# A change to a kernel

A Trainium2 kernel in raw Bass. Each change is traced through the code before it is run; then its result is given, and at the end why.

## The inputs

From the reference program:

~~~python
kernel_name = 'mk_conv_attn_hybrid_d2_conv_nchw384_r4_ec6125'
~~~

The reference program's inputs, by name, type and shape:

~~~text
x: float32 [16, 96, 16, 16]
L0_conv_weight_coord: float32 [1, 4, 2]
L0_conv_radius: float32 [1, 4, 1, 1]
L0_conv_weights: float32 [1, 96, 4]
L1_attn_w_attn: float32 [96, 288]
L1_attn_w_proj: float32 [96, 96]
L1_ffn_W1: float32 [384, 96]
L1_ffn_b1: float32 [384]
L1_ffn_W2: float32 [96, 384]
L1_ffn_b2: float32 [96]
~~~

## The kernel

This version passes the check below. Parts that the changes do not touch are left out, as marked.

~~~python
from contextlib import ExitStack
import numpy as np
import concourse.bass as bass
from concourse import mybir
F32 = mybir.dt.float32
BF16 = mybir.dt.bfloat16
ALU = mybir.AluOpType
ACT = mybir.ActivationFunctionType
AX = mybir.AxisListType
ds = bass.ds
P = 128
B, C, SIDE = 16, 96, 16
T = SIDE * SIDE
NT = T // P
HEADS = 6
HD = C // HEADS
KSIZE = 11
POINTS = 4
PAIRS = B // 2
HID = 4 * C
HC = HID // P
QGROUPS = 5
GB = B // QGROUPS
GT = GB * T
HALF = GT // 2
GN_GROUP = 3
W1_ROWS = HID // QGROUPS
W2_ROWS = C // QGROUPS
GN_EPS, LN_EPS, Q_EPS, QB = 1e-5, 1e-5, 1e-5, 128.0
NEG = -1e30
SLOTS = [(0, 0), (0, 1), (0, 2), (1, 0), (1, 1), (2, 0)]
KROWS = len(SLOTS) * HD
LN2_COLS = [slice(0, (QGROUPS - 1) * GB * NT), slice((QGROUPS - 1) * GB * NT, QGROUPS * GB * NT)]
RING = 4
def shape_constants():
# ... lines 36 to 49 left out
    lay = lambda t: np.tile(t.reshape(NT, P, 1, HD), (1, 1, 2 * HEADS, 1)).transpose(1, 0, 2, 3).reshape(P, -1)
# ... lines 51 to 55 left out
N_GRID = SIDE + NT * SIDE
N_ROPE = NT * 2 * C
O_COS, O_SIN, O_SAME = N_GRID, N_GRID + N_ROPE, N_GRID + 2 * N_ROPE
N_CONST = O_SAME + C
def build(nc, x, weight_coord, radius, conv_w, w_attn, w_proj, w1, b1, w2, b2, const, out):
    x_v = x.rearrange("b c h w -> c b (h w)")
    out_v = out.rearrange("b c h w -> c b (h w)")
    with ExitStack() as ctx:
        def sb(name, shape, dt=F32):
            return ctx.enter_context(nc.sbuf_tensor(name, shape, dt))
        def sem(name):
            return ctx.enter_context(nc.semaphore(name))
        x_ring = sb("x_ring", [C, 2, 2, T])
        xn_ring = sb("xn_ring", [C, 2, 2, T])
        tok = sb("tok", [P, B, NT, C])
# ... lines 71 to 79 left out
        ident = sb("ident", [P, P])
# ... lines 81 to 83 left out
        ones = sb("ones", [P, P])
# ... lines 85 to 105 left out
        stack = sb("stack", [P, RING, HEADS, 2, T], BF16)
        x_all = stack[0:C, :, :, :, :].rearrange("p r h s n -> p (r h s n)").bitcast(F32)[:, 0:B * T]
        x_all = x_all.rearrange("c (b n) -> c b n", b=B)
        v_ring = sb("v_ring", [P, 2, NT, HEADS, 2 * HD])
        pt_ring = sb("pt_ring", [P, 2, HEADS, T + P])
        nmax = sb("nmax", [P, 2, HEADS * NT])
        nmax_t = sb("nmax_t", [HEADS * NT, 2, P], BF16)
        o_ring = sb("o_ring", [C, 2, 2 * T])
        rsum = sb("rsum", [P, NT * HEADS])
        o_norm = sb("o_norm", [P, NT, C])
        ot_ring = sb("ot_ring", [C, 2, T])
        ln2_st = sb("ln2_st", [P, B * NT, 6])
# ... lines 118 to 122 left out
        w1_b = sb("w1_b", [C, HID])
        w2_in = sb("w2_in", [C, HID])
        w2_b = sb("w2_b", [P, HC, C])
        w_sum = sb("w_sum", [P, 2, QGROUPS])
        w_mean = sb("w_mean", [P, 2, QGROUPS])
# ... lines 128 to 145 left out
        bank = ctx.enter_context(nc.psum_tensor("bank", [P, 8, 512], F32))
# ... lines 147 to 152 left out
        s_setup = sem("s_setup")
        s_id16 = sem("s_id16")
        s_vones = sem("s_vones")
# ... lines 156 to 168 left out
        s_wsum = sem("s_wsum")
        s_wps = sem("s_wps")
        s_wmean = sem("s_wmean")
        s_wcen = sem("s_wcen")
        s_wsign = sem("s_wsign")
        s_wready = sem("s_wready")
        s_xn = sem("s_xn")
        s_xnt = sem("s_xnt")
        s_xs = sem("s_xs")
        s_cv = sem("s_cv")
        s_tok = sem("s_tok")
# ... lines 180 to 185 left out
        s_lt = sem("s_lt")
        s_qkv = sem("s_qkv")
        s_qk = sem("s_qk")
        s_vc = sem("s_vc")
# ... lines 190 to 194 left out
        s_rest = sem("s_rest")
# ... lines 196 to 198 left out
        s_mrow = [sem(f"s_mrow{i}") for i in range(RING)]
        s_sq = sem("s_sq")
        s_max = sem("s_max")
        s_mt = sem("s_mt")
        s_mtc = sem("s_mtc")
# ... lines 204 to 212 left out
        s_ont = sem("s_ont")
        s_ontc = sem("s_ontc")
        s_proj = sem("s_proj")
        s_res = sem("s_res")
        s_l2st = sem("s_l2st")
# ... lines 218 to 244 left out
        block = ctx.enter_context(nc.Block())
        def wait(eng, semaphore, count):
            if isinstance(count, int) and count <= 0:
                return
            eng.wait_ge(semaphore, count)
        def wait_apart(eng, semaphore, count):
            if not isinstance(count, int):
                eng.compute_val(count)
            eng.wait_ge(s_ident, 1)
            wait(eng, semaphore, count)
        def run(eng, step, first, unroll, laps, last):
            for n in range(first):
                step(0, n)
            with eng.Fori(0, laps) as i:
                for u in range(unroll):
                    step(i, first + u)
            for n in range(first + unroll * laps, last):
                step(0, n)
        A = dict(first=3, unroll=2, laps=2, last=PAIRS + 3)
        BB = dict(first=2, unroll=RING, laps=3, last=B + 1)
        C_STEPS = QGROUPS + 2
        @block.sync
        def _(sp):
            sp.dma_start(cst[:], const).then_inc(s_small, 16)
            sp.dma_start(x_all[:, 0:4, :], x_v[:, 0:4, :]).then_inc(s_xall[0], 16)
            sp.dma_start(x_all[:, 8:12, :], x_v[:, 8:12, :]).then_inc(s_xall[2], 16)
            for k in range(2):
                sp.dma_start(x_ring[:, k, :, :], x_v[:, 2 * k:2 * k + 2, :]).then_inc(s_xr[k], 16)
            sp.dma_start(wa[:], w_attn).then_inc(s_weights, 16)
            sp.dma_start(wp[:], w_proj).then_inc(s_weights, 16)
            def load_x(i, n0):
                wait(sp, s_cv, n0 - 1 + 2 * i)
                b = 2 * n0 + 4 * i
                sp.dma_start(x_ring[:, n0 % 2, :, :], x_v[:, ds(b, 2), :]).then_inc(s_xr[n0 % 2], 16)
            with sp.Fori(0, PAIRS // 2 - 1) as i:
                for u in range(2):
                    load_x(i, 2 + u)
            sp.wait_ge(s_xn, PAIRS)
            def stack_image(i, n0):
                b, slot = n0 + RING * i, n0 % RING
                wait_apart(sp, s_p0, b + 1)
                wait(sp, s_p1, b + 1)
                wait(sp, s_p2, b + 1)
                wait(sp, s_sk, 3 * (b - RING + 1))
                for r, (kp, qp) in enumerate(SLOTS):
                    q_part = parts[0:C, ds((b * 6 + qp) * T, T)]
                    src = bass.AP(q_part.tensor, q_part.offset, [q_part.ap[0], [(3 + kp - qp) * T, 2], [1, T]])
                    dst = stack[r * HD:(r + 1) * HD, slot, :, :, :].rearrange("d h s n -> d (h s n)")
                    sp.dma_start(dst, src).then_inc(s_stack[slot], 16)
            def max_row(i, n0):
                b, slot = n0 + RING * i, n0 % RING
                wait(sp, s_mtc, b + 1)
                for t in range(NT):
                    dst = stack[KROWS:KROWS + 1, slot, :, 0, t * P:(t + 1) * P]
                    sp.dma_start(dst, nmax_t[t * HEADS:(t + 1) * HEADS, n0 % 2, :]).then_inc(s_mrow[slot], 16)
            for n in range(3):
                stack_image(0, n)
            max_row(0, 0)
            def step_b(i, n0):
                if n0 + 1 < B:
                    max_row(i, n0 + 1)
                if n0 + 3 < B:
                    stack_image(i, n0 + 3)
            run(sp, step_b, first=1, unroll=RING, laps=3, last=B + 1)
            for g in range(QGROUPS):
                sp.wait_ge(s_out, g + 1)
                sp.dma_start(out_v[:, g * GB:(g + 1) * GB, :],
                             out_ring[:, g % 2, :].rearrange("c (b n) -> c b n", b=GB)).then_inc(s_store[g % 2], 16)
            sp.wait_ge(s_out, QGROUPS + 1)
            sp.dma_start(out_v[:, B - 1, :], out_ring[:, 1, 0:T]).then_inc(s_store[1], 16)
            sp.wait_ge(s_store[0], 16 * 3)
            sp.wait_ge(s_store[1], 16 * 3)
        @block.gpsimd
        def _(pool):
# ... lines 319 to 348 left out
            def third(i, n0, u):
                b = 2 * (n0 + 2 * i) + u
                wait(pool, s_p1, b + 1)
                nc.gpsimd.tensor_tensor(parts_v[:, ds(2 * b, 2), 2, :], rest_ring[:, u], parts_v[:, ds(2 * b, 2), 1, :],
                                        ALU.subtract).then_inc(s_p2, 1)
            def step_a(i, n0):
                if 1 <= n0 <= PAIRS:
                    wait(pool, s_lnvar, n0 + 2 * i)
                    nc.gpsimd.tensor_tensor(ln_rstd[:, (n0 - 1) % 2, :], ln_var[:, (n0 - 1) % 2, :], mhalf[:, 0:4],
                                            ALU.pow).then_inc(s_lnrstd, 1)
                if 2 <= n0 <= PAIRS + 1:
                    rope(i, n0 - 2, 0)
                if n0 >= 3:
                    third(i, n0 - 3, 1)
                if 2 <= n0 <= PAIRS + 1:
                    rope(i, n0 - 2, 1)
                    third(i, n0 - 2, 0)
            run(pool, step_a, **A)
            def step_b(i, n0):
                if n0 >= B:
                    return
                for hp in range(3):
                    wait_apart(pool, s_exp, 3 * (n0 + RING * i) + hp + 1)
                    v = pt_ring[:, n0 % 2, 2 * hp:2 * hp + 2, 0:2 * P]
                    nc.gpsimd.affine_select(out=v, in_=v, compare_op=ALU.is_ge, fill=0.0, base=0,
                                            pattern=[[0, 2], [0, 2], [1, P]], channel_multiplier=-1).then_inc(s_sel, 1)
            run(pool, step_b, **BB)
            def second_rstd(k):
                cols = LN2_COLS[k]
                pool.wait_ge(s_l2var, k + 1)
                nc.gpsimd.tensor_tensor(ln2_rstd[:, cols], ln2_var[:, cols], mhalf[:, cols],
                                        ALU.pow).then_inc(s_l2rstd, 1)
            def second_norm(g):
                pool.wait_ge(s_l2rstd, 1 if g < QGROUPS - 1 else 2)
                wait(pool, s_x2t, 2 * (g - 1))
                cols = slice(GB * NT * g, GB * NT * (g + 1))
                t_g = tok[:, GB * g:GB * (g + 1), :, :].rearrange("p b t c -> p (b t) c")
                nc.gpsimd.tensor_tensor(x2_ring[:, g % 2], t_g, ln2_mean[:, cols].unsqueeze(2).broadcast_to(
                    [P, GB * NT, C]), ALU.subtract).then_inc(s_x2m, 1)
                pool.wait_ge(s_x2m, g + 1)
                nc.gpsimd.tensor_tensor(x2_ring[:, g % 2], x2_ring[:, g % 2], ln2_rstd[:, cols].unsqueeze(
                    2).broadcast_to([P, GB * NT, C]), ALU.mult).then_inc(s_x2, 1)
# ... lines 391 to 407 left out
        def _(act):
# ... lines 409 to 426 left out
            def step_a(i, n0):
                j = n0 + 2 * i
                def qkv_out(q, u):
                    b = 2 * q + u
                    wait(act, s_qkv, b + 1)
                    wait(act, s_rope, b - 1)
                    nc.scalar.copy(qk_ring[:, u, :].rearrange("p (t c) -> p t c", t=NT),
                                   bank[:, 5:7, 0:2 * C]).then_inc(s_qk, 1)
                    nc.scalar.copy(v_all[:, ds(b, 1), :, :].rearrange("p o t c -> p (o t) c"),
                                   bank[:, 5:7, 2 * C:3 * C]).then_inc(s_vc, 1)
                def first_parts(u):
                    b = 2 * (j - 2) + u
                    wait(act, s_qkt, b + 1)
                    nc.scalar.copy(parts_v[:, ds(2 * b, 2), 0, :], bank[0:C, 7, :].rearrange("c (s n) -> c s n", s=2)).then_inc(s_p0, 1)
                if 2 <= n0 <= PAIRS + 1:
                    qkv_out(j - 2, 1)
                    first_parts(0)
                if 1 <= n0 <= PAIRS:
                    wait(act, s_xlt, j)
                    wait(act, s_qkv, 2 * j - 4)
                    nc.scalar.copy(lt_ring[:, (n0 - 1) % 2, :], bank[0:C, 4, :]).then_inc(s_lt, 1)
                if n0 < PAIRS:
                    act.wait_ge(s_cv, j + 1)
                    nc.scalar.copy(tok[:, ds(2 * j, 2), :, :],
                                   bank[:, 2 + n0 % 2, 0:NT * 2 * C].rearrange("p (t b c) -> p b t c", t=NT, b=2)
                                   ).then_inc(s_tok, 1)
                if 2 <= n0 <= PAIRS + 1:
                    first_parts(1)
                if 1 <= n0 <= PAIRS:
                    qkv_out(j - 1, 0)
            run(act, step_a, **A)
            act.wait_ge(s_wcen, 2)
            nc.scalar.activation(w1_b[:, 0:QGROUPS * W1_ROWS], w1_b[:, 0:QGROUPS * W1_ROWS], ACT.Sign)
            nc.scalar.activation(w2_b[:, :, 0:QGROUPS * W2_ROWS], w2_b[:, :, 0:QGROUPS * W2_ROWS],
                                 ACT.Sign).then_inc(s_wsign, 1)
            def max_out(i, n0):
                b = n0 + RING * i
                wait(act, s_mt, b + 1)
                prev = (n0 - 2) % RING
                wait(act, s_mrow[prev], 16 * NT * ((n0 - 2) // RING + i + 1))
                nc.scalar.copy(nmax_t[:, n0 % 2, :], bank[0:HEADS * NT, 5, 3 * P:4 * P]).then_inc(s_mtc, 1)
            max_out(0, 0)
            def step_b(i, n0):
                b = n0 + RING * i
                s = n0 % 2
                if n0 + 1 < B:
                    max_out(i, n0 + 1)
                def exps(hp):
                    act.wait_ge(s_sk, 3 * b + hp + 1)
                    wait(act, s_pv, b - 1)
                    nc.scalar.activation(pt_ring[:, s, 2 * hp:2 * hp + 2, :], bank[:, 3:5, 0:T + P], ACT.Exp,
                                         scale=float(HD) ** -0.5).then_inc(s_exp, 1)
                if n0 < B:
                    exps(0)
                    nc.scalar.copy(v_ring[:, s, :, :, 0:HD].rearrange("p t h d -> p (t h) d"),
                                   v_all[:, ds(b, 1), :, :].rearrange("p o t (h d) -> p (o t h) d", d=HD)
                                   ).then_inc(s_v, 1)
                if n0 >= 1:
                    wait(act, s_pv, b)
                    wait(act, s_otr, b - 2)
                    nc.scalar.copy(o_ring[:, 1 - s, :], bank[0:C, 7, :]).then_inc(s_o, 1)
                if n0 < B:
                    exps(1)
                    exps(2)
                if n0 >= 1:
                    wait(act, s_ont, b)
                    wait(act, s_proj, b - 2)
                    nc.scalar.copy(ot_ring[:, 1 - s, :], bank[0:C, 6, 0:T]).then_inc(s_ontc, 1)
            act.wait_ge(s_vones, 1)
            run(act, step_b, **BB)
            def channel_major(g):
                for half in range(2):
                    act.wait_ge(s_x2t, 2 * g + half + 1)
                    wait(act, s_f1, 2 * HC * (g - 1))
                    nc.scalar.copy(x2t_ring[:, g % 2, half * HALF:(half + 1) * HALF],
                                   bank[0:C, half, 0:HALF]).then_inc(s_x2c, 1)
            def hidden(g, r):
                act.wait_ge(s_f1, 2 * HC * g + r + 1)
                wait(act, s_h, 2 * (g - 1))
                nc.scalar.activation(y1_ring[:, g % 2, r * HALF:(r + 1) * HALF], bank[:, 2 + r % 2, 0:HALF],
                                     ACT.Identity, bias=b1_s[:, r % HC:r % HC + 1]).then_inc(s_y1, 1)
            def gelu(g, half):
                act.wait_ge(s_clip1, 2 * g + half + 1)
                wait(act, s_f2, 2 * (g - 1))
                cols = slice(half * HC * HALF, (half + 1) * HC * HALF)
                nc.scalar.activation(h_ring[:, g % 2, cols], y1_ring[:, g % 2, cols], ACT.Gelu,
                                     scale=lim1[:, g % 2, 0:1]).then_inc(s_h, 1)
            def output(g):
                for half in range(2):
                    act.wait_ge(s_f2, 2 * g + half + 1)
                    wait(act, s_out, g - 1)
                    nc.scalar.activation(y2_ring[:, g % 2, half * HALF:(half + 1) * HALF],
                                         bank[0:C, 4 + half, 0:HALF], ACT.Identity, bias=b2_s[:, 0:1]).then_inc(s_y2, 1)
# ... lines 520 to 532 left out
        def _(dve):
# ... lines 534 to 589 left out
            def weigh(i, n0):
                j, s = n0 + 2 * i, n0 % 2
                dve.wait_ge(s_xnt, j + 1)
                wait(dve, s_cv, j - 1)
                src = bank[:, s, 0:NT * 2 * C].rearrange("p (k c) -> p k c", c=C)
                for p in range(POINTS):
                    w = cw_bc[:, :, p].unsqueeze(1).broadcast_to([P, NT * 2, C])
                    last = nc.vector.tensor_tensor(xs_ring[:, s, p].rearrange("p t b c -> p (t b) c"), src, w, ALU.mult)
                last.then_inc(s_xs, 1)
# ... lines 599 to 607 left out
            def cosines(i, n0, u):
                b = 2 * (n0 + 2 * i) + u
                dve.wait_ge(s_qk, b + 1)
                wait(dve, s_rope, b - 1)
                nc.vector.tensor_tensor(rc_ring[:, u, :], qk_ring[:, u, :], cst[:, O_COS:O_COS + N_ROPE],
                                        ALU.mult).then_inc(s_rcos, 1)
            def second_parts(i, n0, u):
                b = 2 * (n0 + 2 * i) + u
                dve.wait_ge(s_p0, b + 1)
                wait(dve, s_p2, b - 1)
                nc.vector.tensor_tensor(rest_ring[:, u], bank[0:C, 7, :].rearrange("c (s n) -> c s n", s=2),
                                        parts_v[:, ds(2 * b, 2), 0, :], ALU.subtract).then_inc(s_rest, 1)
                dve.wait_ge(s_rest, b + 1)
                nc.vector.tensor_copy(parts_v[:, ds(2 * b, 2), 1, :], rest_ring[:, u]).then_inc(s_p1, 1)
            def step_a(i, n0):
                j = n0 + 2 * i
                if n0 + 1 < PAIRS:
                    normalise(i, n0 + 1)
                if 1 <= n0 <= PAIRS:
                    s = (n0 - 1) % 2
                    wait_apart(dve, s_tok, j)
                    for t in range(4):
                        nc.vector.bn_stats(ln_st[:, s, t, :], tok[:, ds(2 * (j - 1) + t // 2, 1), t % 2, :]
                                           .rearrange("p o c -> p (o c)")).then_inc(s_lnst, 1)
                    wait_apart(dve, s_lnst, 4 * j)
                    for t in range(4):
                        last = nc.vector.bn_aggr(ln_mv[:, s, t, :], ln_st[:, s, t, :])
                    last.then_inc(s_lnmv, 1)
                    dve.wait_ge(s_lnmv, j)
                    nc.vector.tensor_scalar(ln_var[:, s, :], ln_mv[:, s, :, 1], LN_EPS, None,
                                            ALU.add).then_inc(s_lnvar, 1)
                if 2 <= n0 <= PAIRS + 1:
                    cosines(i, n0 - 2, 0)
                if n0 >= 3:
                    second_parts(i, n0 - 3, 1)
                if 1 <= n0 <= PAIRS:
                    s = (n0 - 1) % 2
                    dve.wait_ge(s_lnrstd, j)
                    wait(dve, s_xlt, j - 2)
                    for t in range(4):
                        last = nc.vector.tensor_scalar(
                            xl_ring[:, s, t, :], tok[:, ds(2 * (j - 1) + t // 2, 1), t % 2, :].rearrange(
                                "p o c -> p (o c)"), ln_mv[:, s, t, 0:1], ln_rstd[:, s, t:t + 1],
                            ALU.subtract, ALU.mult)
                    last.then_inc(s_xl, 1)
                if 2 <= n0 <= PAIRS + 1:
                    cosines(i, n0 - 2, 1)
                if n0 + 1 < PAIRS:
                    weigh(i, n0 + 1)
                if 2 <= n0 <= PAIRS + 1:
                    second_parts(i, n0 - 2, 0)
            run(dve, step_a, **A)
            dve.wait_ge(s_wps, 1)
            nc.vector.tensor_scalar(w_mean[0:C, 0, :], bank[0:C, 7, 0:QGROUPS], 1.0 / (W1_ROWS * C), None, ALU.mult)
            nc.vector.tensor_scalar(w_mean[:, 1, :], bank[:, 7, QGROUPS:2 * QGROUPS], 1.0 / (W2_ROWS * HID), None,
                                    ALU.mult).then_inc(s_wmean, 1)
            dve.wait_ge(s_wmean, 1)
            v1 = w1_b[:, 0:QGROUPS * W1_ROWS].rearrange("c (g r) -> c g r", g=QGROUPS)
            nc.vector.tensor_tensor(v1, v1, w_mean[0:C, 0, :].unsqueeze(2).broadcast_to([C, QGROUPS, W1_ROWS]),
                                    ALU.subtract).then_inc(s_wcen, 1)
            for k in range(HC):
                v2 = w2_b[:, k, 0:QGROUPS * W2_ROWS].rearrange("p (g r) -> p g r", g=QGROUPS)
                last = nc.vector.tensor_tensor(
                    v2, v2, w_mean[:, 1, :].unsqueeze(2).broadcast_to([P, QGROUPS, W2_ROWS]), ALU.subtract)
            last.then_inc(s_wcen, 1)
            nc.vector.memset(w1_b[:, QGROUPS * W1_ROWS:HID], 0.0)
            nc.vector.memset(w2_b[:, :, QGROUPS * W2_ROWS:C], 0.0).then_inc(s_wready, 1)
            def maxima(i, n0, h):
                b = n0 + RING * i
                dve.wait_ge(s_sq, HEADS * b + h + 1)
                if h == 0:
                    wait(dve, s_mt, b - 1)
                for t in range(NT):
                    first = t * P
                    last = nc.vector.tensor_reduce(nmax[:, n0 % 2, HEADS * t + h:HEADS * t + h + 1],
                                                   bank[:, h % 3, first:first + (t + 1) * P],
                                                   op=ALU.max, axis=AX.X, negate=True)
                last.then_inc(s_max, 1)
            for n in range(2):
                for h in range(HEADS):
                    maxima(0, n, h)
            def second_stats(k):
                cols = LN2_COLS[k]
                even, odd = ln2_st[:, cols, 1], ln2_st[:, cols, 4]
                dve.wait_ge(s_l2st, cols.stop // NT)
                nc.vector.tensor_tensor(ln2_mean[:, cols], even, odd, ALU.add)
                nc.vector.tensor_tensor(ln2_tmp[:, 0, cols], even, odd, ALU.subtract)
                nc.vector.tensor_tensor(ln2_tmp[:, 1, cols], ln2_st[:, cols, 2], ln2_st[:, cols, 5],
                                        ALU.add).then_inc(s_l2mv, 1)
                dve.wait_ge(s_l2mv, 2 * k + 1)
                nc.vector.tensor_scalar(ln2_mean[:, cols], ln2_mean[:, cols], 0.5, None, ALU.mult)
                nc.vector.tensor_scalar(ln2_tmp[:, 1, cols], ln2_tmp[:, 1, cols], 1.0 / C, LN_EPS, ALU.mult, ALU.add)
                nc.vector.scalar_tensor_tensor(ln2_tmp[:, 2, cols], ln2_tmp[:, 0, cols], 0.25, ln2_tmp[:, 0, cols],
                                               ALU.mult, ALU.mult).then_inc(s_l2mv, 1)
                dve.wait_ge(s_l2mv, 2 * k + 2)
                nc.vector.tensor_tensor(ln2_var[:, cols], ln2_tmp[:, 1, cols], ln2_tmp[:, 2, cols],
                                        ALU.add).then_inc(s_l2var, 1)
            def step_b(i, n0):
                b = n0 + RING * i
                if n0 == B:
                    second_stats(0)
                if n0 + 2 < B:
                    for h in range(4):
                        maxima(i, n0 + 2, h)
                if n0 >= 1:
                    dve.wait_ge(s_otr, b)
                    o = bank[:, 5, 0:4 * C].rearrange("p (n k) -> p n k", k=2 * HD)
                    nc.vector.reciprocal(rsum[:], o[:, :, HD]).then_inc(s_rsum, 1)
                    dve.wait_ge(s_rsum, b)
                    wait(dve, s_ont, b - 1)
                    nc.vector.tensor_tensor(o_norm[:].rearrange("p t (h d) -> p (t h) d", d=HD), o[:, :, 0:HD],
                                            rsum[:].unsqueeze(2).broadcast_to([P, NT * HEADS, HD]),
                                            ALU.mult).then_inc(s_on, 1)
                if n0 + 2 < B:
                    for h in range(4, HEADS):
                        maxima(i, n0 + 2, h)
                if n0 >= 1:
                    dve.wait_ge(s_proj, b)
                    t_b = tok[:, ds(b - 1, 1), :, :].rearrange("p o t c -> p (o t) c")
                    nc.vector.tensor_tensor(t_b, bank[:, 6, T:T + NT * C].rearrange("p (t c) -> p t c", t=NT), t_b,
                                            ALU.add).then_inc(s_res, 1)
                    wait_apart(dve, s_res, b)
                    for t in range(NT):
                        last = nc.vector.bn_stats(
                            ln2_st[:, ds(2 * (b - 1) + t, 1), :].rearrange("p o k -> p (o k)"),
                            tok[:, ds(b - 1, 1), t, :].rearrange("p o c -> p (o c)"))
                    last.then_inc(s_l2st, 1)
            run(dve, step_b, **BB)
            second_stats(1)
            def bounds(gmax, lim, signal, count):
                nc.vector.tensor_scalar(gmax[:, 2:3], gmax[:, 1:2], Q_EPS, None, ALU.add).then_inc(signal[0], 1)
                dve.wait_ge(signal[0], 3 * count - 2)
                nc.vector.reciprocal(gmax[:, 3:4], gmax[:, 2:3]).then_inc(signal[0], 1)
                top = (QB - Q_EPS) / QB
                nc.vector.tensor_scalar(lim[:, 1:2], gmax[:, 2:3], top, None, ALU.mult)
                nc.vector.tensor_scalar(lim[:, 2:3], gmax[:, 2:3], -top, None, ALU.mult).then_inc(signal[0], 1)
                dve.wait_ge(signal[0], 3 * count)
                nc.vector.tensor_scalar(lim[:, 0:1], gmax[:, 3:4], QB, None, ALU.mult).then_inc(signal[1], 1)
            def largest_hidden(g, r):
                dve.wait_ge(s_y1, 2 * HC * g + r + 1)
                return nc.vector.tensor_reduce(amax1[:, r:r + 1], y1_ring[:, g % 2, r * HALF:(r + 1) * HALF],
                                               op=ALU.max, axis=AX.X, apply_absolute_value=True)
# ... lines 750 to 796 left out
        def _(pe):
# ... lines 798 to 833 left out
            def transpose_qk(i, n0, u):
                b = 2 * (n0 + 2 * i) + u
                pe.wait_ge(s_rope, b + 1)
                wait(pe, s_rest, b)
                for side in range(2):
                    for t in range(NT):
                        last = nc.tensor.transpose(bank[0:C, 7, side * T + t * P:side * T + (t + 1) * P],
                                                   qr_ring[:, u, (2 * t + side) * C:(2 * t + side + 1) * C], ident[:])
                last.then_inc(s_qkt, 1)
            def project_qkv(i, n0, u):
                b = 2 * (n0 + 2 * i) + u
                wait(pe, s_qk, b)
                wait(pe, s_vc, b)
                for t in range(NT):
                    last = nc.tensor.matmul(bank[:, 5 + t, 0:3 * C],
                                            lt_ring[:, n0 % 2, (2 * u + t) * P:(2 * u + t + 1) * P], wa[:],
                                            start=True, stop=True)
                last.then_inc(s_qkv, 1)
# ... lines 852 to 854 left out
            def step_a(i, n0):
                j = n0 + 2 * i
                if n0 < PAIRS:
                    pe.wait_ge(s_xr[n0 % 2], 16 * (n0 // 2 + i + 1))
                    pe.wait_ge(s_xs, j + 1)
                    wait(pe, s_tok, j - 1)
                    convolve(i, n0, 0, 0)
                if n0 + 1 < PAIRS:
                    transpose_pair(i, n0 + 1)
                if 2 <= n0 <= PAIRS + 1:
                    project_qkv(i, n0 - 2, 1)
                if n0 < PAIRS:
                    convolve(i, n0, 0, 1)
                    convolve(i, n0, 1, 0)
                if 2 <= n0 <= PAIRS + 1:
                    transpose_qk(i, n0 - 2, 0)
                if 1 <= n0 <= PAIRS:
                    pe.wait_ge(s_xl, j)
                    wait(pe, s_lt, j - 1)
                    for t in range(4):
                        last = nc.tensor.transpose(bank[0:C, 4, t * P:(t + 1) * P], xl_ring[:, (n0 - 1) % 2, t, :],
                                                   ident[:])
                    last.then_inc(s_xlt, 1)
                if n0 < PAIRS:
                    convolve(i, n0, 1, 1).then_inc(s_cv, 1)
                if 2 <= n0 <= PAIRS + 1:
                    transpose_qk(i, n0 - 2, 1)
                if 1 <= n0 <= PAIRS:
                    pe.wait_ge(s_lt, j)
                    project_qkv(i, n0 - 1, 0)
            run(pe, step_a, **A)
            pe.wait_ge(s_rest, B)
            pe.wait_ge(s_tok, PAIRS)
            pe.wait_ge(s_id16, 1)
            pe.wait_ge(s_vones, 1)
            pe.wait_ge(s_setup, 1)
            pe.wait_ge(s_wsum, 2)
            nc.tensor.matmul(bank[0:C, 7, 0:QGROUPS], ones[0:C, 0:C], w_sum[0:C, 0, :], start=True, stop=True)
            nc.tensor.matmul(bank[:, 7, QGROUPS:2 * QGROUPS], ones[:], w_sum[:, 1, :], start=True,
                             stop=True).then_inc(s_wps, 1)
            def scores_q(i, n0, h):
                b, slot = n0 + RING * i, n0 % RING
                if h == 0:
                    pe.wait_ge(s_stack[slot], 16 * len(SLOTS) * (n0 // RING + i + 1))
                wait(pe, s_max, HEADS * b + h - 2)
                for t in range(NT):
                    first, size = t * P, (t + 1) * P
                    nc.tensor.matmul(bank[:, h % 3, first:first + size],
                                     stack[0:KROWS, slot, h, 0, t * P:(t + 1) * P],
                                     stack[0:KROWS, slot, h, 1, 0:size], start=True, stop=False)
                    last = nc.tensor.matmul(bank[:, h % 3, first + t * P:first + size], ident16[:], mask16[:],
                                            start=False, stop=True)
                last.then_inc(s_sq, 1)
            def scores_k(i, n0, hp):
                b, slot = n0 + RING * i, n0 % RING
                if hp == 0:
                    pe.wait_ge(s_mrow[slot], 16 * NT * (n0 // RING + i + 1))
                wait(pe, s_exp, 3 * b + hp)
                for e in range(2):
                    h = 2 * hp + e
                    nc.tensor.matmul(bank[:, 3 + e, P:P + T], stack[0:KROWS + 1, slot, h, 1, 0:P],
                                     stack[0:KROWS + 1, slot, h, 0, :], start=True, stop=True)
                    last = nc.tensor.matmul(bank[:, 3 + e, 0:P], stack[0:KROWS + 1, slot, h, 1, P:T],
                                            stack[0:KROWS + 1, slot, h, 0, P:T], start=True, stop=True)
                last.then_inc(s_sk, 1)
            def transpose_max(i, n0):
                b = n0 + RING * i
                pe.wait_ge(s_max, HEADS * (b + 1))
                wait(pe, s_mtc, b)
                wait(pe, s_on, b - 2)
                nc.tensor.transpose(bank[0:HEADS * NT, 5, 3 * P:4 * P], nmax[:, n0 % 2, :], ident[:]).then_inc(s_mt, 1)
            def weighted_values(i, n0):
                b, s = n0 + RING * i, n0 % 2
                pe.wait_ge(s_sel, 3 * (b + 1))
                pe.wait_ge(s_v, b + 1)
                wait(pe, s_o, b)
                for g in range(2):
                    for t in range(NT):
                        for e in range(3):
                            h = 3 * g + e
                            rows = slice(2 * HD * e, 2 * HD * (e + 1))
                            w = v_ring[:, s, t, h, :]
                            if t == 0:
                                nc.tensor.matmul(bank[rows, 7, g * T:(g + 1) * T], w, pt_ring[:, s, h, P:P + T],
                                                 start=True, stop=False)
                            else:
                                last = nc.tensor.matmul(bank[rows, 7, g * T + P:(g + 1) * T], w,
                                                        pt_ring[:, s, h, 0:P], start=False, stop=True)
                last.then_inc(s_pv, 1)
            def transpose_o(i, n0):
                b, s = n0 + RING * i, n0 % 2
                pe.wait_ge(s_o, b + 1)
                wait(pe, s_mtc, b + 3 if n0 + 2 < B else B)
                wait(pe, s_on, b)
                for t in range(NT):
                    for g in range(2):
                        k = 2 * t + g
                        last = nc.tensor.transpose(bank[:, 5, k * C:(k + 1) * C],
                                                   o_ring[:, s, g * T + t * P:g * T + (t + 1) * P], ident[0:C, 0:C])
                last.then_inc(s_otr, 1)
            def transpose_norm(i, n0):
                b = n0 + RING * i
                pe.wait_ge(s_on, b + 1)
                wait(pe, s_res, b)
                for t in range(NT):
                    last = nc.tensor.transpose(bank[0:C, 6, t * P:(t + 1) * P], o_norm[:, t, :], ident[:])
                last.then_inc(s_ont, 1)
            def project_out(i, n0):
                b, s = n0 + RING * i, n0 % 2
                pe.wait_ge(s_ontc, b + 1)
                for t in range(NT):
                    last = nc.tensor.matmul(bank[:, 6, T + t * C:T + (t + 1) * C], ot_ring[:, s, t * P:(t + 1) * P],
                                            wp[:], start=True, stop=True)
                last.then_inc(s_proj, 1)
            for n in range(2):
                for h in range(HEADS):
                    scores_q(0, n, h)
            transpose_max(0, 0)
            pe.wait_ge(s_wmean, 1)
            def step_b(i, n0):
                if n0 + 1 < B:
                    transpose_max(i, n0 + 1)
                for hp in range(3):
                    if n0 < B:
                        scores_k(i, n0, hp)
                    if n0 + 2 < B:
                        for h in (2 * hp, 2 * hp + 1):
                            scores_q(i, n0 + 2, h)
                    if n0 >= 1 and hp == 0:
                        weighted_values(i, n0 - 1)
                    if n0 >= 1 and hp == 1:
                        transpose_o(i, n0 - 1)
                if n0 >= 1:
                    transpose_norm(i, n0 - 1)
                    project_out(i, n0 - 1)
            run(pe, step_b, **BB)
            pe.wait_ge(s_res, B)
            pe.wait_ge(s_wsign, 1)
            pe.wait_ge(s_wready, 1)
            def transpose_x2(g):
                pe.wait_ge(s_x2, g + 1)
                for half in range(2):
                    wait(pe, s_x2c, 2 * (g - 1) + half + 1)
                    for t in range(3):
                        last = nc.tensor.transpose(bank[0:C, half, t * P:(t + 1) * P], x2_ring[:, g % 2, 3 * half + t, :],
                                                   ident[:])
                    last.then_inc(s_x2t, 1)
            def first_product(g, r):
                half, k = r // HC, r % HC
                pe.wait_ge(s_x2c, 2 * g + half + 1)
                wait(pe, s_y1, 2 * HC * g + r - 1)
                nc.tensor.matmul(bank[:, 2 + r % 2, 0:HALF], w1_b[:, k * P:(k + 1) * P],
                                 x2t_ring[:, g % 2, half * HALF:(half + 1) * HALF],
                                 start=True, stop=True).then_inc(s_f1, 1)
            def second_product(g, half):
                pe.wait_ge(s_h, 2 * g + half + 1)
                wait(pe, s_y2, 2 * (g - 1) + half + 1)
                for k in range(HC):
                    r = half * HC + k
                    last = nc.tensor.matmul(bank[0:C, 4 + half, 0:HALF], w2_b[:, k, :],
                                            h_ring[:, g % 2, r * HALF:(r + 1) * HALF],
                                            start=(k == 0), stop=(k == HC - 1))
                last.then_inc(s_f2, 1)
            def residual(g):
                wait(pe, s_out, g)
                for half in range(2):
                    for t in range(3):
                        k = 3 * half + t
                        last = nc.tensor.transpose(bank[0:C, 6 + half, t * P:(t + 1) * P],
                                                   tok[:, GB * g + k // NT, k % NT, :], ident[:])
                last.then_inc(s_t2t, 1)
# ... lines 1026 to 1044 left out
_INS = ["x", "L0_conv_weight_coord", "L0_conv_radius", "L0_conv_weights", "L1_attn_w_attn", "L1_attn_w_proj",
        "L1_ffn_W1", "L1_ffn_b1", "L1_ffn_W2", "L1_ffn_b2"]
def kernel(**inputs):
# ... lines 1048 to 1053 left out
    for name in _INS:
        a = _np.ascontiguousarray(inputs[name])
        arrays[f"in_{name}"] = a
        args.append(nc.dram_tensor(f"in_{name}", a.shape, _mybir.dt.from_np(a.dtype), kind="ExternalInput").ap())
    table = shape_constants()
    arrays["in_const"] = table
    args.append(nc.dram_tensor("in_const", table.shape, _mybir.dt.float32, kind="ExternalInput").ap())
    args.append(nc.dram_tensor("out_0", (B, C, SIDE, SIDE), _mybir.dt.float32, kind="ExternalOutput").ap())
# ... lines 1062 to 1065 left out
~~~

## The check

Each version is built for the chip and then run in the instruction-level simulator with its race detector on. The run must end, and the outputs must be finite and agree with the reference within bounds. A version can fail by a data race, a semaphore race, a deadlock, NaN or inf, wrong values, a read of memory that it has not written, or a refusal by the build. The simulator fills memory that was never written with NaN and refuses most reads of bytes that still belong to an earlier tile. The race detector takes semaphore waits and drains, with what follows from them, as order. Queue order serves between TensorE's matmuls and transposes, except in the row-tile case below; on another engine it does not order a compute instruction's write after an earlier compute instruction's read, whatever the distance. It also counts as data races, when nothing orders them, two engines on one PSUM bank and 32-partition quadrant, reads included; two matmuls from different row tiles of one tiling mode into one bank and quadrant; and two Pool instructions in which different Q7 cores both read or both write the same 16 partitions, the cores being counted from each operand's start partition. A wait on an engine's compute instruction covers its earlier compute instructions. Most reads of SBUF or PSUM bytes last written under another tensor's name are refused, padding included.

## Change 1, to the kernel above

~~~diff
--- before.py
+++ after.py
@@ -108,8 +108,8 @@
         x_all = x_all.rearrange("c (b n) -> c b n", b=B)
         v_ring = sb("v_ring", [P, 2, NT, HEADS, 2 * HD])
         pt_ring = sb("pt_ring", [P, 2, HEADS, T + P])
-        nmax = sb("nmax", [P, 2, HEADS * NT])
-        nmax_t = sb("nmax_t", [HEADS * NT, 2, P], BF16)
+        nmax = sb("nmax", [P, 2, NT * HEADS])
+        nmax_t = sb("nmax_t", [NT * HEADS, 2, P], BF16)
         o_ring = sb("o_ring", [C, 2, 2 * T])
         rsum = sb("rsum", [P, NT * HEADS])
         o_norm = sb("o_norm", [P, NT, C])
@@ -252,16 +252,16 @@
                 eng.compute_val(count)
             eng.wait_ge(s_ident, 1)
             wait(eng, semaphore, count)
-        def run(eng, step, first, unroll, laps, last):
-            for n in range(first):
+        def run(eng, step, first, unroll, laps, last, start=0):
+            for n in range(start, first):
                 step(0, n)
             with eng.Fori(0, laps) as i:
                 for u in range(unroll):
                     step(i, first + u)
             for n in range(first + unroll * laps, last):
                 step(0, n)
-        A = dict(first=3, unroll=2, laps=2, last=PAIRS + 3)
-        BB = dict(first=2, unroll=RING, laps=3, last=B + 1)
+        A = dict(first=3, unroll=2, laps=2, last=PAIRS)
+        BB = dict(start=2, first=2, unroll=RING, laps=3, last=B + 2)
         C_STEPS = QGROUPS + 2
         @block.sync
         def _(sp):
@@ -291,21 +291,11 @@
                     src = bass.AP(q_part.tensor, q_part.offset, [q_part.ap[0], [(3 + kp - qp) * T, 2], [1, T]])
                     dst = stack[r * HD:(r + 1) * HD, slot, :, :, :].rearrange("d h s n -> d (h s n)")
                     sp.dma_start(dst, src).then_inc(s_stack[slot], 16)
-            def max_row(i, n0):
-                b, slot = n0 + RING * i, n0 % RING
-                wait(sp, s_mtc, b + 1)
-                for t in range(NT):
-                    dst = stack[KROWS:KROWS + 1, slot, :, 0, t * P:(t + 1) * P]
-                    sp.dma_start(dst, nmax_t[t * HEADS:(t + 1) * HEADS, n0 % 2, :]).then_inc(s_mrow[slot], 16)
-            for n in range(3):
+            for n in range(RING):
                 stack_image(0, n)
-            max_row(0, 0)
-            def step_b(i, n0):
-                if n0 + 1 < B:
-                    max_row(i, n0 + 1)
-                if n0 + 3 < B:
-                    stack_image(i, n0 + 3)
-            run(sp, step_b, first=1, unroll=RING, laps=3, last=B + 1)
+            with sp.Fori(0, B // RING - 1) as i:
+                for n in range(RING):
+                    stack_image(i, RING + n)
             for g in range(QGROUPS):
                 sp.wait_ge(s_out, g + 1)
                 sp.dma_start(out_v[:, g * GB:(g + 1) * GB, :],
@@ -372,6 +362,10 @@
                     v = pt_ring[:, n0 % 2, 2 * hp:2 * hp + 2, 0:2 * P]
                     nc.gpsimd.affine_select(out=v, in_=v, compare_op=ALU.is_ge, fill=0.0, base=0,
                                             pattern=[[0, 2], [0, 2], [1, P]], channel_multiplier=-1).then_inc(s_sel, 1)
+            for n in range(3):
+                step_a(0, PAIRS + n)
+                if n:
+                    step_b(0, n - 1)
             run(pool, step_b, **BB)
             def second_rstd(k):
                 cols = LN2_COLS[k]
@@ -455,20 +449,23 @@
                 if 1 <= n0 <= PAIRS:
                     qkv_out(j - 1, 0)
             run(act, step_a, **A)
-            act.wait_ge(s_wcen, 2)
-            nc.scalar.activation(w1_b[:, 0:QGROUPS * W1_ROWS], w1_b[:, 0:QGROUPS * W1_ROWS], ACT.Sign)
-            nc.scalar.activation(w2_b[:, :, 0:QGROUPS * W2_ROWS], w2_b[:, :, 0:QGROUPS * W2_ROWS],
-                                 ACT.Sign).then_inc(s_wsign, 1)
             def max_out(i, n0):
                 b = n0 + RING * i
                 wait(act, s_mt, b + 1)
                 prev = (n0 - 2) % RING
                 wait(act, s_mrow[prev], 16 * NT * ((n0 - 2) // RING + i + 1))
-                nc.scalar.copy(nmax_t[:, n0 % 2, :], bank[0:HEADS * NT, 5, 3 * P:4 * P]).then_inc(s_mtc, 1)
-            max_out(0, 0)
+                nc.scalar.copy(nmax_t[:, n0 % 2, :], bank[0:NT * HEADS, 5, 3 * P:4 * P]).then_inc(s_mtc, 1)
+                act.wait_ge(s_mtc, b + 1)
+                for t in range(NT):
+                    act.dma_start(stack[KROWS:KROWS + 1, n0 % RING, :, 0, t * P:(t + 1) * P],
+                                  nmax_t[t * HEADS:(t + 1) * HEADS, n0 % 2, :]).then_inc(s_mrow[n0 % RING], 16)
             def step_b(i, n0):
                 b = n0 + RING * i
                 s = n0 % 2
+                if n0 >= 2:
+                    wait(act, s_ont, b - 1)
+                    wait(act, s_proj, b - 2)
+                    nc.scalar.copy(ot_ring[:, s, :], bank[0:C, 6, 0:T]).then_inc(s_ontc, 1)
                 if n0 + 1 < B:
                     max_out(i, n0 + 1)
                 def exps(hp):
@@ -481,18 +478,23 @@
                     nc.scalar.copy(v_ring[:, s, :, :, 0:HD].rearrange("p t h d -> p (t h) d"),
                                    v_all[:, ds(b, 1), :, :].rearrange("p o t (h d) -> p (o t h) d", d=HD)
                                    ).then_inc(s_v, 1)
-                if n0 >= 1:
+                if 1 <= n0 <= B:
                     wait(act, s_pv, b)
                     wait(act, s_otr, b - 2)
                     nc.scalar.copy(o_ring[:, 1 - s, :], bank[0:C, 7, :]).then_inc(s_o, 1)
                 if n0 < B:
                     exps(1)
                     exps(2)
-                if n0 >= 1:
-                    wait(act, s_ont, b)
-                    wait(act, s_proj, b - 2)
-                    nc.scalar.copy(ot_ring[:, 1 - s, :], bank[0:C, 6, 0:T]).then_inc(s_ontc, 1)
             act.wait_ge(s_vones, 1)
+            step_a(0, PAIRS)
+            act.wait_ge(s_wcen, 2)
+            nc.scalar.activation(w1_b[:, 0:QGROUPS * W1_ROWS], w1_b[:, 0:QGROUPS * W1_ROWS], ACT.Sign)
+            nc.scalar.activation(w2_b[:, :, 0:QGROUPS * W2_ROWS], w2_b[:, :, 0:QGROUPS * W2_ROWS],
+                                 ACT.Sign).then_inc(s_wsign, 1)
+            max_out(0, 0)
+            for n in range(2):
+                step_a(0, PAIRS + 1 + n)
+                step_b(0, n)
             run(act, step_b, **BB)
             def channel_major(g):
                 for half in range(2):
@@ -657,21 +659,6 @@
                 if 2 <= n0 <= PAIRS + 1:
                     second_parts(i, n0 - 2, 0)
             run(dve, step_a, **A)
-            dve.wait_ge(s_wps, 1)
-            nc.vector.tensor_scalar(w_mean[0:C, 0, :], bank[0:C, 7, 0:QGROUPS], 1.0 / (W1_ROWS * C), None, ALU.mult)
-            nc.vector.tensor_scalar(w_mean[:, 1, :], bank[:, 7, QGROUPS:2 * QGROUPS], 1.0 / (W2_ROWS * HID), None,
-                                    ALU.mult).then_inc(s_wmean, 1)
-            dve.wait_ge(s_wmean, 1)
-            v1 = w1_b[:, 0:QGROUPS * W1_ROWS].rearrange("c (g r) -> c g r", g=QGROUPS)
-            nc.vector.tensor_tensor(v1, v1, w_mean[0:C, 0, :].unsqueeze(2).broadcast_to([C, QGROUPS, W1_ROWS]),
-                                    ALU.subtract).then_inc(s_wcen, 1)
-            for k in range(HC):
-                v2 = w2_b[:, k, 0:QGROUPS * W2_ROWS].rearrange("p (g r) -> p g r", g=QGROUPS)
-                last = nc.vector.tensor_tensor(
-                    v2, v2, w_mean[:, 1, :].unsqueeze(2).broadcast_to([P, QGROUPS, W2_ROWS]), ALU.subtract)
-            last.then_inc(s_wcen, 1)
-            nc.vector.memset(w1_b[:, QGROUPS * W1_ROWS:HID], 0.0)
-            nc.vector.memset(w2_b[:, :, QGROUPS * W2_ROWS:C], 0.0).then_inc(s_wready, 1)
             def maxima(i, n0, h):
                 b = n0 + RING * i
                 dve.wait_ge(s_sq, HEADS * b + h + 1)
@@ -683,9 +670,6 @@
                                                    bank[:, h % 3, first:first + (t + 1) * P],
                                                    op=ALU.max, axis=AX.X, negate=True)
                 last.then_inc(s_max, 1)
-            for n in range(2):
-                for h in range(HEADS):
-                    maxima(0, n, h)
             def second_stats(k):
                 cols = LN2_COLS[k]
                 even, odd = ln2_st[:, cols, 1], ln2_st[:, cols, 4]
@@ -707,31 +691,60 @@
                 if n0 == B:
                     second_stats(0)
                 if n0 + 2 < B:
-                    for h in range(4):
+                    for h in range(2):
                         maxima(i, n0 + 2, h)
-                if n0 >= 1:
+                if n0 >= 2:
+                    dve.wait_ge(s_proj, b - 1)
+                    t_b = tok[:, ds(b - 2, 1), :, :].rearrange("p o t c -> p (o t) c")
+                    nc.vector.tensor_tensor(t_b, bank[:, 6, T:T + NT * C].rearrange("p (t c) -> p t c", t=NT), t_b,
+                                            ALU.add).then_inc(s_res, 1)
+                if n0 + 2 < B:
+                    for h in range(2, 4):
+                        maxima(i, n0 + 2, h)
+                if n0 >= 2:
+                    wait_apart(dve, s_res, b - 1)
+                    for t in range(NT):
+                        last = nc.vector.bn_stats(
+                            ln2_st[:, ds(2 * (b - 2) + t, 1), :].rearrange("p o k -> p (o k)"),
+                            tok[:, ds(b - 2, 1), t, :].rearrange("p o c -> p (o c)"))
+                    last.then_inc(s_l2st, 1)
+                if 1 <= n0 <= B:
                     dve.wait_ge(s_otr, b)
                     o = bank[:, 5, 0:4 * C].rearrange("p (n k) -> p n k", k=2 * HD)
                     nc.vector.reciprocal(rsum[:], o[:, :, HD]).then_inc(s_rsum, 1)
+                if n0 + 2 < B:
+                    maxima(i, n0 + 2, 4)
+                if 1 <= n0 <= B:
                     dve.wait_ge(s_rsum, b)
                     wait(dve, s_ont, b - 1)
                     nc.vector.tensor_tensor(o_norm[:].rearrange("p t (h d) -> p (t h) d", d=HD), o[:, :, 0:HD],
                                             rsum[:].unsqueeze(2).broadcast_to([P, NT * HEADS, HD]),
                                             ALU.mult).then_inc(s_on, 1)
                 if n0 + 2 < B:
-                    for h in range(4, HEADS):
-                        maxima(i, n0 + 2, h)
-                if n0 >= 1:
-                    dve.wait_ge(s_proj, b)
-                    t_b = tok[:, ds(b - 1, 1), :, :].rearrange("p o t c -> p (o t) c")
-                    nc.vector.tensor_tensor(t_b, bank[:, 6, T:T + NT * C].rearrange("p (t c) -> p t c", t=NT), t_b,
-                                            ALU.add).then_inc(s_res, 1)
-                    wait_apart(dve, s_res, b)
-                    for t in range(NT):
-                        last = nc.vector.bn_stats(
-                            ln2_st[:, ds(2 * (b - 1) + t, 1), :].rearrange("p o k -> p (o k)"),
-                            tok[:, ds(b - 1, 1), t, :].rearrange("p o c -> p (o c)"))
-                    last.then_inc(s_l2st, 1)
+                    maxima(i, n0 + 2, 5)
+            step_a(0, PAIRS)
+            for n in range(2):
+                for h in range(HEADS):
+                    maxima(0, n, h)
+            step_a(0, PAIRS + 1)
+            dve.wait_ge(s_wps, 1)
+            nc.vector.tensor_scalar(w_mean[0:C, 0, :], bank[0:C, 3, 0:QGROUPS], 1.0 / (W1_ROWS * C), None, ALU.mult)
+            nc.vector.tensor_scalar(w_mean[:, 1, :], bank[:, 3, QGROUPS:2 * QGROUPS], 1.0 / (W2_ROWS * HID), None,
+                                    ALU.mult).then_inc(s_wmean, 1)
+            dve.wait_ge(s_wmean, 1)
+            v1 = w1_b[:, 0:QGROUPS * W1_ROWS].rearrange("c (g r) -> c g r", g=QGROUPS)
+            nc.vector.tensor_tensor(v1, v1, w_mean[0:C, 0, :].unsqueeze(2).broadcast_to([C, QGROUPS, W1_ROWS]),
+                                    ALU.subtract).then_inc(s_wcen, 1)
+            for k in range(HC):
+                v2 = w2_b[:, k, 0:QGROUPS * W2_ROWS].rearrange("p (g r) -> p g r", g=QGROUPS)
+                last = nc.vector.tensor_tensor(
+                    v2, v2, w_mean[:, 1, :].unsqueeze(2).broadcast_to([P, QGROUPS, W2_ROWS]), ALU.subtract)
+            last.then_inc(s_wcen, 1)
+            nc.vector.memset(w1_b[:, QGROUPS * W1_ROWS:HID], 0.0)
+            nc.vector.memset(w2_b[:, :, QGROUPS * W2_ROWS:C], 0.0).then_inc(s_wready, 1)
+            step_b(0, 0)
+            step_a(0, PAIRS + 2)
+            step_b(0, 1)
             run(dve, step_b, **BB)
             second_stats(1)
             def bounds(gmax, lim, signal, count):
@@ -883,15 +896,6 @@
                     pe.wait_ge(s_lt, j)
                     project_qkv(i, n0 - 1, 0)
             run(pe, step_a, **A)
-            pe.wait_ge(s_rest, B)
-            pe.wait_ge(s_tok, PAIRS)
-            pe.wait_ge(s_id16, 1)
-            pe.wait_ge(s_vones, 1)
-            pe.wait_ge(s_setup, 1)
-            pe.wait_ge(s_wsum, 2)
-            nc.tensor.matmul(bank[0:C, 7, 0:QGROUPS], ones[0:C, 0:C], w_sum[0:C, 0, :], start=True, stop=True)
-            nc.tensor.matmul(bank[:, 7, QGROUPS:2 * QGROUPS], ones[:], w_sum[:, 1, :], start=True,
-                             stop=True).then_inc(s_wps, 1)
             def scores_q(i, n0, h):
                 b, slot = n0 + RING * i, n0 % RING
                 if h == 0:
@@ -922,7 +926,7 @@
                 pe.wait_ge(s_max, HEADS * (b + 1))
                 wait(pe, s_mtc, b)
                 wait(pe, s_on, b - 2)
-                nc.tensor.transpose(bank[0:HEADS * NT, 5, 3 * P:4 * P], nmax[:, n0 % 2, :], ident[:]).then_inc(s_mt, 1)
+                nc.tensor.transpose(bank[0:NT * HEADS, 5, 3 * P:4 * P], nmax[:, n0 % 2, :], ident[:]).then_inc(s_mt, 1)
             def weighted_values(i, n0):
                 b, s = n0 + RING * i, n0 % 2
                 pe.wait_ge(s_sel, 3 * (b + 1))
@@ -966,27 +970,47 @@
                     last = nc.tensor.matmul(bank[:, 6, T + t * C:T + (t + 1) * C], ot_ring[:, s, t * P:(t + 1) * P],
                                             wp[:], start=True, stop=True)
                 last.then_inc(s_proj, 1)
-            for n in range(2):
-                for h in range(HEADS):
-                    scores_q(0, n, h)
-            transpose_max(0, 0)
-            pe.wait_ge(s_wmean, 1)
             def step_b(i, n0):
                 if n0 + 1 < B:
                     transpose_max(i, n0 + 1)
                 for hp in range(3):
                     if n0 < B:
                         scores_k(i, n0, hp)
+                    if n0 >= 2 and hp == 0:
+                        project_out(i, n0 - 2)
                     if n0 + 2 < B:
                         for h in (2 * hp, 2 * hp + 1):
                             scores_q(i, n0 + 2, h)
-                    if n0 >= 1 and hp == 0:
+                    if 1 <= n0 <= B and hp == 0:
                         weighted_values(i, n0 - 1)
-                    if n0 >= 1 and hp == 1:
+                    if 1 <= n0 <= B and hp == 1:
                         transpose_o(i, n0 - 1)
-                if n0 >= 1:
+                if 1 <= n0 <= B:
                     transpose_norm(i, n0 - 1)
-                    project_out(i, n0 - 1)
+            step_a(0, PAIRS)
+            pe.wait_ge(s_xs, PAIRS)
+            pe.wait_ge(s_tok, PAIRS)
+            pe.wait_ge(s_id16, 1)
+            pe.wait_ge(s_vones, 1)
+            pe.wait_ge(s_setup, 1)
+            pe.wait_ge(s_wsum, 2)
+            nc.tensor.matmul(bank[0:C, 3, 0:QGROUPS], ones[0:C, 0:C], w_sum[0:C, 0, :], start=True, stop=True)
+            nc.tensor.matmul(bank[:, 3, QGROUPS:2 * QGROUPS], ones[:], w_sum[:, 1, :], start=True,
+                             stop=True).then_inc(s_wps, 1)
+            for n in range(2):
+                for h in range(HEADS):
+                    scores_q(0, n, h)
+            pe.wait_ge(s_vc, B - 1)
+            transpose_max(0, 0)
+            pe.wait_ge(s_mtc, 1)
+            step_a(0, PAIRS + 1)
+            pe.wait_ge(s_wmean, 1)
+            pe.wait_ge(s_lt, PAIRS)
+            pe.wait_ge(s_vc, B)
+            step_b(0, 0)
+            step_a(0, PAIRS + 2)
+            pe.wait_ge(s_rest, B)
+            step_b(0, 1)
             run(pe, step_b, **BB)
             pe.wait_ge(s_res, B)
             pe.wait_ge(s_wsign, 1)
~~~

### Trace

1. Hunks in order.
 - `nmax`, `nmax_t`: `HEADS * NT` becomes `NT * HEADS`, 12 both ways.
 - `run` gains `start`; `A` ends at `last=PAIRS` (8); `BB` becomes start 2, first 2, laps 3, last 18.
 - SP: `max_row` leaves; `stack_image` runs four times and then in a `Fori(0, 3)` (`stack` slots, `s_stack`, `s_sk`).
 - Pool: `step_a(0, 8..10)` is interleaved with `step_b(0, 0..1)`.
 - ACT: the `s_wcen` wait and the Sign pair move after `step_a(0, PAIRS)`; `max_out` now issues the row DMAs (`nmax_t`, `stack` row 96, `s_mrow`); the `ot_ring` copy moves to the next step's head; a hand-written handoff appears.
 - DVE: the weight-mean block moves after `step_a(0, PAIRS + 1)` and reads bank 3 instead of 7; the residual and `bn_stats` lag one step more; maxima are re-spread.
 - PE: the weight sums go to bank 3; `project_out` lags one step; the handoff uses `s_xs`, `s_vc`, `s_mtc`, `s_lt`, `s_rest`.

2. Trip counts. For `A`: n = 0, 1, 2, then the loop covers 3..6 (n0 = 3, 4 with i = 0, 1), then n = 7. Steps 8, 9 and 10 must be called by hand. Pool calls all three. DVE calls `step_a(0, PAIRS)`, `+ 1`, `+ 2`. PE does too. ACT calls `step_a(0, PAIRS)` and then `step_a(0, PAIRS + 1 + n)` for n = 0, 1. For `BB`: the loop covers b = 2..13, the tail n = 14..17. With steps 0 and 1 by hand, no step is lost or doubled.

3. SP. `stack_image(i, RING + n)` gives b = 4 + n + 4i, so 4..15, slot n. `wait(sp, s_sk, 3 * (b - RING + 1))` for b = 4 is 3, all of `scores_k` for image 0; for b = 15 it is 36, image 11. Slot reuse is closed by that line, since PE has issued `scores_q` of the same image before. Images 0 and 1 need `s_p2` of 2; Pool's `third(i, n0 - 3, 1)` at n0 = 3 already gives image 1. So the first two images reach `stack` without any of the hand-called steps.

4. ACT row DMAs. Does the DMA read `nmax_t` before the copy has landed? `act.wait_ge(s_mtc, b + 1)` stands between. Does the next copy into the same half overwrite a DMA source? For n0 = 2, prev = 0 and the wait is `s_mrow[0]` >= 32, both DMAs of image 0. For n0 = 0 the count is 16·2·(-1 + 0 + 1) = 0 and no wait is emitted. Stack row 96 of slot n0 % 4 was last read by `scores_k` of image n0 - 4; `s_mt` >= b + 1 comes from a later PE instruction, so the reads are covered. Closed.

5. PE handoff, first part. `step_a(0, 8)` does `project_qkv(6, 1)`, `transpose_qk(6, 0)`, the xl transposes of pair 7, `transpose_qk(6, 1)`, and `project_qkv(7, 0)`. Then `s_xs` >= 8 means DVE finished `weigh` on banks 0 and 1; `s_tok` >= 8 means ACT finished banks 2 and 3. The sums into bank 3 and `scores_q` into banks 0 to 2 are then ordered. `pe.wait_ge(s_vc, B - 1)` asks 15, images 0..14, before `transpose_max` writes bank 5. After it come `pe.wait_ge(s_mtc, 1)` and only then `step_a(0, 9)`, which holds `project_qkv(7, 1)`.

6. ACT handoff. `step_a(0, 8)`, j = 8: `qkv_out(6, 1)` is b = 13, raising `s_qk` to 14; `first_parts(0)` is b = 12; the lt copy; `first_parts(1)` is b = 13, `s_p0` to 14; `qkv_out(7, 0)` is b = 14, `s_qk` to 15. Counted from the start: n0 = 1 gives image 0, n0 = 2 gives images 1 and 2, and so on, so after n0 = 8 images 0..14 are out and `s_qk` is exactly 15. The next ACT instruction is `act.wait_ge(s_wcen, 2)`.

7. DVE handoff. Who raises `s_wcen`? The printed lines are `ALU.subtract).then_inc(s_wcen, 1)` for v1 and `last.then_inc(s_wcen, 1)` after the HC loop, two increments, both behind `dve.wait_ge(s_wps, 1)` and both placed after `step_a(0, PAIRS + 1)`. What does that step need? At n0 = 9, `if 2 <= n0 <= PAIRS + 1` holds. `cosines(7, 0)` is b = 14 and waits `s_qk` >= 15: met. `second_parts(6, 1)` is b = 13 and waits `s_p0` >= 14: met. The normalisation block is skipped. `cosines(7, 1)` is b = 15 and runs `dve.wait_ge(s_qk, b + 1)`, which is 16.

8. Can `s_qk` reach 16 there? The sixteenth increment is `qkv_out(j - 2, 1)` with j = 9, inside ACT's `step_a(0, 9)`. ACT reaches it only in `for n in range(2): step_a(0, PAIRS + 1 + n)`, after the `s_wcen` wait, the Signs and `max_out(0, 0)`. So ACT waits for `s_wcen` = 2 from DVE while DVE waits for `s_qk` = 16 from ACT. Even past that, `second_parts(7, 0)` would wait `s_p0` >= 15 from the same ACT step.

9. Could another engine break it? PE cannot: it stands at `s_mtc` >= 1, which `max_out(0, 0)` on ACT raises, also after the `s_wcen` wait. Its `project_qkv(7, 1)` lies behind that wait. Pool's `step_a(0, 9)` finishes `rope(7, 0)`, then needs `s_rcos` or the like from DVE (rope is left out) and raises neither semaphore in its printed lines. In the old code ACT finished all of phase A before waiting on `s_wcen`, and DVE likewise finished phase A before producing it, which is why the pair was harmless there.

10. Is anything met earlier? DVE's first maxima wait `s_sq` and read banks 0 to 2, written by PE after step 5's waits; `s_max` lets `scores_q` reuse a bank three heads later, with at least `h - 2` maxima complete. Bank 3's reads are never reached. `nmax` is fully written by twelve reductions per image before `transpose_max` waits `s_max` >= 6. No unordered access or unwritten read shows before the stop. Operands keep their engines' legal memories; the ACT DMA is SBUF to SBUF on a queue that the Trainium skill's DMA page lists for plain DMAs.

11. Rest of phase B, briefly. The lagged `ot_ring` copy at n0 waits `s_ont` >= b - 1 and `s_proj` >= b - 2, which keeps bank 6 free of PE; `project_out(n0 - 2)` waits `s_ontc` >= n0 - 1, raised at the head of the same ACT step. At n0 = 17 the indices are image 15, slot 1 on both sides. This schedule is consistent but is not reached.

12. Weighing: the cycle of steps 6 to 8 depends on no timing; DVE and ACT issue in program order and each waits for an increment behind the other's wait. The forecast is a deadlock at the handoff, with ACT at `s_wcen` >= 2, DVE at `s_qk` >= 16 and PE at `s_mtc` >= 1.

Verdict before the run: it deadlocks (chance of passing: 2 in 100).

### Result

The version deadlocked.

~~~text
DeadlockException: Deadlock detected!
simulate(): machine quiescent with 8 timeline(s) still parked — deadlock:
  Core 0: DVE waits for ACT, ACT waits for DVE.
  The program has branches, so an instruction said to be still to come may never run.
  Core 0: DVE is stuck at I-1984 (EventSemaphore, just before kernel.py:614): s_qk (Sem145) is 15 and must be >= 16. ACT I-966 (TensorCopy, kernel.py:427) would add 1, but comes 6 instructions after I-957, where ACT is stuck.
  Core 0: ACT is stuck at I-957 (Activation, kernel.py:491): s_wcen (Sem129) is 0 and must be >= 2. DVE I-1995 (TensorTensor, kernel.py:736) would add 1, but comes 7 instructions after I-1984, where DVE is stuck; 1 more instruction would add to it.
  Core 0: PL is stuck at I-547 (EventSemaphore, just before kernel.py:329): s_qk (Sem145) is 15 and must be >= 16. ACT I-966 (TensorCopy, kernel.py:427) would add 1, but comes 6 instructions after I-957, where ACT is stuck.
  Core 0: PE is stuck at I-3096 (EventSemaphore, just before kernel.py:861): s_mtc (Sem166) is 0 and must be >= 1. ACT I-960 (TensorCopy, kernel.py:457) would add 1, but comes 2 instructions after I-957, where ACT is stuck; 7 more instructions would add to it.
  Core 0: SP is stuck at I-4027 (FusedRegOps, just before kernel.py:293): s_sk (Sem167) is 0 and must be >= 3. PE I-3121 (Matmult, kernel.py:921) would add 1, but comes 19 instructions after I-3096, where PE is stuck; 23 more instructions would add to it.
~~~

## Trying a fix

Steps 7 and 8 found this cycle: DVE holds at `s_qk` 15 of 16 and ACT at `s_wcen` 0 of 2; Pool, PE and SP wait downstream. Moving the Sign pair below ACT's hand-called steps frees `s_qk` and still signals `s_wsign` before its late PE wait.

~~~diff
--- before.py
+++ after.py
@@ -488,12 +488,12 @@
             act.wait_ge(s_vones, 1)
             step_a(0, PAIRS)
+            max_out(0, 0)
+            for n in range(2):
+                step_a(0, PAIRS + 1 + n)
+                step_b(0, n)
             act.wait_ge(s_wcen, 2)
             nc.scalar.activation(w1_b[:, 0:QGROUPS * W1_ROWS], w1_b[:, 0:QGROUPS * W1_ROWS], ACT.Sign)
             nc.scalar.activation(w2_b[:, :, 0:QGROUPS * W2_ROWS], w2_b[:, :, 0:QGROUPS * W2_ROWS],
                                  ACT.Sign).then_inc(s_wsign, 1)
-            max_out(0, 0)
-            for n in range(2):
-                step_a(0, PAIRS + 1 + n)
-                step_b(0, n)
             run(act, step_b, **BB)
             def channel_major(g):
~~~

`max_out(0, 0)` raises `s_mtc` to 1, PE projects image 15, and ACT raises `s_qk` to 16 and `s_p0` to 16. DVE then finishes `step_a(0, 9)` and both `s_wcen` increments without needing the Signs. No count changes. The remaining risk is the lagged phase B, never executed so far: its printed waits on banks 3 to 7 close on recount, but a buffer shared in left-out lines could still race. Chance of passing: 84 in 100.

The patched version passed the check.

The run confirms that the cycle is gone and that the lagged phase B ends without a race or a wrong value; the patched version was not run on a chip. The patch cures the fault by reordering, with no wait added or loosened. It gives up only the early place of the Sign pair, now behind ACT's `step_b(0, 1)`. DVE's mean block ahead of its `step_a(0, PAIRS + 1)` was another place to mend, untested.

## Why change 1 failed

The rule comes from the code and the message: each engine meets its waits in program order, so an increment behind a wait cannot help to satisfy that wait.

In the first kernel ACT and DVE each ended `run(..., step_a, **A)` before reaching the `s_wcen` handoff.

A chip would hang as well (not run): the Trainium skill's hang page names an unsatisfiable set of semaphore waits as a cause.

The trace in hindsight. The forecast of a deadlock was right, and steps 6 to 8 decided it.

Step 9 guessed over the left-out `rope`: "then needs `s_rcos` or the like from DVE". Pool is in fact parked at `s_qk` >= 16, an ACT increment; the conclusion that Pool cannot break the cycle stands.

The first run reported no race or unwritten read before the stop, as step 10 held. The patched version bears out step 11's view that the lagged phase B schedule is consistent.

To carry over. When steps of a software-pipelined phase are peeled out and interleaved by hand with a block that two engines hand to each other, list each engine's waits and increments in program order, and check that no engine's awaited count is raised behind a wait on that same engine's later work, directly or through waits on other engines.
